# A change to a kernel

A Trainium2 kernel in raw Bass. Each change is traced through the code before it is run; then its result is given, and at the end why.

## The inputs

From the reference program:

~~~python
kernel_name = 'mk_adaln_attn_ffn_d1_seqx_r8_ba4d8b'
~~~

The reference program's inputs, by name, type and shape:

~~~text
x: float32 [8, 128, 512]
itok_B_0_23: int32 [8]
itok_B_4_50: int32 [8]
L0_cond_W: float32 [512, 512]
L0_cond_b: float32 [512]
L0_cond_lora_As: float32 [32, 512, 16]
L0_cond_lora_Bs: float32 [32, 16, 512]
L0_attn_scales_q: float32 [4, 4096]
L0_attn_scales_k: float32 [4, 1024]
L0_attn_scales_v: float32 [4, 1024]
L0_attn_scales_o: float32 [32, 512]
L0_attn_qw_q: int32 [512, 4096]
L0_attn_qw_k: int32 [512, 1024]
L0_attn_qw_v: int32 [512, 1024]
L0_attn_qw_o: int32 [4096, 512]
L0_cond2_A: float32 [64, 512, 16]
L0_cond2_B: float32 [64, 16, 512]
L0_ffn_gamma: float32 [512]
L0_ffn_beta: float32 [512]
L0_ffn_w1: float32 [512, 512]
L0_ffn_b1: float32 [512]
L0_ffn_w3: float32 [512, 512]
L0_ffn_b3: float32 [512]
~~~

## The kernel

This version passes the check below. Parts that the changes do not touch are left out, as marked.

~~~python
import concourse.bass as bass
from concourse import mybir
from contextlib import ExitStack
import numpy as np
F32 = mybir.dt.float32
F32R = mybir.dt.float32r
BF16 = mybir.dt.bfloat16
F16 = mybir.dt.float16
I32 = mybir.dt.int32
ALU = mybir.AluOpType
ACT = mybir.ActivationFunctionType
AX = mybir.AxisListType
P = 128
B = 8
D = 512
T = B * P
C = D // P
NH, NKV = 32, 8
REP = NH // NKV
R = 16
HALF = T // 2
HB = B // 2
ZERO = 8.0
SCALE = float(1.0 / np.sqrt(np.float32(P)))
MASKED = -3.0e38
MAGIC = 12582912.0
HALF_ZERO = 1536.0
# ... lines 28 to 33 stand in the diff
def shape_constants():
    t = np.zeros((P, K_END), np.float32)
    t[:, K_ID:K_ID + P] = np.eye(P, dtype=np.float32)
    inv = (np.float32(1.0) / np.power(np.float32(10000.0), np.arange(0, P, 2, dtype=np.float32) / np.float32(P)))
    ang = (np.arange(P, dtype=np.float32)[None, :] * inv.astype(np.float32)[:, None]).astype(np.float32)
    t[:, K_COS:K_COS + P] = np.concatenate([np.cos(ang), np.cos(ang)], 0)
    t[:, K_SIN:K_SIN + P] = np.concatenate([-np.sin(ang), np.sin(ang)], 0)
    t[:, K_TRI:K_TRI + P] = np.where(np.arange(P)[:, None] >= np.arange(P)[None, :], 0.0, MASKED)
    t[:, K_ONE:K_ONE + P] = 1.0
    t[:, K_BLK:K_BLK + B] = np.arange(P)[:, None] // R == np.arange(B)[None, :]
    t[:, K_MAG] = HALF_MAGIC
    t[:, K_PAR:K_PAR + 2] = np.arange(P)[:, None] // R % 2 == np.arange(2)[None, :]
    return t
def build(nc, x, ids_a, ids_b, W, bias, lora_a, lora_b, sc_q, sc_k, sc_v, sc_o, qw_q, qw_k, qw_v, qw_o,
# ... lines 48 to 50 left out
    with ctx:
        ctx.enter_context(nc.allow_non_contiguous_dma(reason="a bias of 512 values, one per partition"))
        def sb(name, shape, dt=F32):
            return ctx.enter_context(nc.sbuf_tensor(name, shape, dt))
        def sem(name):
            return ctx.enter_context(nc.semaphore(name))
        consts = sb("consts", [P, K_END])
        ident, ones = consts[:, K_ID:K_ID + P], consts[:, K_ONE:K_ONE + P]
        tri = consts[:, K_TRI:K_TRI + P]
        cos, sin = consts[:, K_COS:K_COS + P], consts[:, K_SIN:K_SIN + P]
        low_mask = consts[:, K_BLK:K_BLK + B]
        magic = consts[:, K_MAG:K_MAG + 1]
        parity = consts[:, K_PAR:K_PAR + 2]
        ident_b = sb("ident_b", [P, P], BF16)
        ident_h = sb("ident_h", [P, P], F16)
# ... lines 66 to 79 stand in the diff
        kT = sb("kT", [P, T])
        qT = sb("qT", [P, 2, T])
        v_now = sb("v_now", [P, B, P])
        raw_q = sb("raw_q", [P, 2, HALF])
        raw_k = sb("raw_k", [P, 2, HALF])
        raw_v = sb("raw_v", [P, 2, HALF])
        swap_q = sb("swap_q", [P, 2, HALF])
        swap_k = sb("swap_k", [P, 2, HALF])
        rope_c = sb("rope_c", [P, 2, HALF])
        rope_s = sb("rope_s", [P, 2, HALF])
        probs = sb("probs", [P, 2, 2, HALF])
        probsT = sb("probsT", [P, 2, HALF])
        so_cols = sb("so_cols", [P, NH, C])
        so_now = sb("so_now", [P, 2, C])
        sc_cols = sb("sc_cols", [P, NH + 2 * NKV, C])
        sc_now = sb("sc_now", [P, 4, C])
        negmax = sb("negmax", [P, 2, HB])
# ... lines 97 to 102 stand in the diff
        ff_row = sb("ff_row", [P, 2, D])
        rows = sb("rows", [P, 3, D])
        w_q = sb("w_q", [P, 4, D], BF16)
        y_qT = sb("y_qT", [P, 2, 2, C, P], BF16)
        WT = sb("WT", [P, C, D])
        low_bT = sb("low_bT", [P, C, P])
        low_aT = sb("low_aT", [P, D])
        low_gT = sb("low_gT", [P, D])
        low_sum = sb("low_sum", [P, 2])
        squares = sb("squares", [P, HB])
        b3_col = sb("b3_col", [P, C])
        v_flat = v_now[:, :, :].rearrange("p b n -> p (b n)")
        eight = [stage[:, b, :] for b in range(4)] + [raw_v[:, 0, :], raw_v[:, 1, :], v_flat[:, 0:D], v_flat[:, D:2 * D]]
        x_nat = eight
        W_nat = [raw_q[:, 0, :], raw_q[:, 1, :], raw_k[:, 0, :], raw_k[:, 1, :]]
        lA = qT[:, 0, 0:C * P].rearrange("p (c n) -> p c n", c=C)
        lB = qT[:, 0, C * P:C * P + D]
        nA = qT[:, 1, 0:C * P].rearrange("p (c n) -> p c n", c=C)
        nB = qT[:, 1, C * P:C * P + D]
        uT = raw_v[:, 0, 0:2 * P]
# ... lines 123 to 129 left out
        q_flat = qT[:, :, :].rearrange("p a (b i) -> p (a b) i", i=D)
        y_ln = eight
        resid = [q_flat[:, b, :] for b in range(4)] + [WT[:, b, :] for b in range(4)]
        y_tmp, y_h, y_g = (raw_q, raw_k), rope_c, rope_s
        y_out = [t[:, f, :] for t in (probsT, swap_q, swap_k, probs[:, 1, :, :]) for f in range(2)]
        ids = sb("ids", [1, 2, B], I32)
        stats = sb("stats", [P, B, 6])
        moments = sb("moments", [P, B, 2])
        var = sb("var", [P, B])
        std = sb("std", [P, B])
        rstd = sb("rstd", [P, 3, B])
        y_max = sb("y_max", [P, 2, B])
        y_scale = sb("y_scale", [P, 2, B])
        y_inv = sb("y_inv", [P, 2, B])
        pair = [ctx.enter_context(nc.psum_tensor(f"pair{n}", [P, 2, HALF], F32)) for n in range(3)]
        flow = [ctx.enter_context(nc.psum_tensor(f"flow{n}", [P, HALF], F32)) for n in range(2)]
        banks = [pair[n // 2][:, n % 2, :] for n in range(6)] + [flow[0][:, :], flow[1][:, :]]
        d_const, d_la, d_na, d_bias = sem("d_const"), sem("d_la"), sem("d_na"), sem("d_bias")
        d_w = [sem(f"d_w{n}") for n in range(C)]
        d_x = [sem(f"d_x{b}") for b in range(B)]
        d_tables = sem("d_tables")
        d_ids = sem("d_ids")
        d_sc, d_rows = sem("d_sc"), sem("d_rows")
        d_ff = [sem(f"d_ff{k}") for k in range(2 * C)]
        d_wk, d_wv, d_wq, d_wo = sem("d_wk"), sem("d_wv"), sem("d_wq"), [sem("d_wo0"), sem("d_wo1")]
        d_out = [sem("d_out0"), sem("d_out1")]
        consts_made, dve_own = sem("consts_made"), sem("dve_own")
        xT_done, xT_act, xT_dve = sem("xT_done"), sem("xT_act"), sem("xT_dve")
# ... lines 158 to 164 stand in the diff
        lowT_done, lowT_kept = sem("lowT_done"), sem("lowT_kept")
        early_proj, early_first, early_added = sem("early_proj"), sem("early_first"), sem("early_added")
        early_swap_q, early_swap_k = sem("early_swap_q"), sem("early_swap_k")
        early_cos, early_sin, early_scales = sem("early_cos"), sem("early_sin"), sem("early_scales")
        step_done, act_drained, dve_drained = sem("step_done"), sem("act_drained"), sem("dve_drained")
        swapped_q, swapped_k = sem("swapped_q"), sem("swapped_k")
        q_cos, q_sin, q_roped = sem("q_cos"), sem("q_sin"), sem("q_roped")
        k_cos, k_sin, k_roped = sem("k_cos"), sem("k_sin"), sem("k_roped")
        wk_made, wv_made, wq_made, wo_made = sem("wk_made"), sem("wv_made"), sem("wq_made"), sem("wo_made")
        q_scale_set, k_scale_set, v_scale_set = sem("q_scale_set"), sem("k_scale_set"), sem("v_scale_set")
        vT_done, v_kept = sem("vT_done"), sem("v_kept")
# ... lines 176 to 197 left out
        Q, K, V, O = "q", "k", "v", "o"
# ... lines 199 to 247 left out
        STRIP = 2 * R
        STRIPS = [slice(STRIP * q, STRIP * q + STRIP) for q in range(HB)]
        def lora_place(b):
            a = STRIP * (b % HB) + R * (b // HB)
            return slice(a, a + R)
# ... lines 253 to 256 left out
        RESID = [banks[3], banks[7]] + [banks[4]] * (B - 2)
        LATE_OUT = 4
        def turned_rows(m, b):
            return banks[3 if m and b < B - 1 else 1][:, 0:C * P // 2].bitcast(F16)
        def layer_bank(m, b):
            return banks[((5, 5), (6, 7))[m][b % 2]]
        def rounded_rows(m, b):
            return y_tmp[m][:, b % 2, :].bitcast(F16).rearrange("p (n h) -> p n h", h=2)[:, :, 0]
# ... lines 265 to 277 left out
        half = [slice(0, HALF), slice(HALF, T)]
        def linear_bank(k):
            return banks[k]
        def early_bank(u, j):
            return banks[(j % 2, j, (j + 2) % 4)[(u == 2, u < 2, u == 3).index(True)]]
        def raw(kind):
            return {K: raw_k, V: raw_v}.get(kind, raw_q)
        def early_home(kind, f):
            return raw_v[:, 1, :] if kind == Q and f else raw(kind)[:, f, :]
        def flat(ap):
            return ap.rearrange("p f n -> p (f n)")
# ... lines 289 to 298 left out
        def _(sp):
            for m, chosen in enumerate((ids_a, ids_b)):
                sp.dma_start(ids[0:1, m, :], chosen.unsqueeze(0)).then_inc(d_ids, 16)
            for c in range(C):
                sp.dma_start(W_nat[c], W[seq(c), :]).then_inc(d_w[c], 16)
            sp.wait_ge(d_ids, 32)
            for b in range(B):
                ia = sp.value_load(ids[0:1, 0, b:b + 1], min_val=0, max_val=lora_a.shape[0] - 1)
                sp.dma_start(lA[:, :, lora_place(b)],
                             lora_a[bass.ds(ia, 1), :, :].rearrange("a (c p) r -> p (a c) r", p=P)).then_inc(d_la, 16)
                sp.dma_start(lB[lora_place(b), :],
                             lora_b[bass.ds(ia, 1), :, :].rearrange("a r o -> (a r) o")).then_inc(d_la, 16)
            def load_kv(g):
                wait(sp, wk_made, g)
                wait(sp, wv_made, g)
                for j, (w, landed) in enumerate(((qw_k, d_wk), (qw_v, d_wv))):
                    sp.dma_start(wkv_i[:, j, :, :], w[:, bass.ds(g * P, P)].rearrange("(c p) n -> p c n", p=P)).then_inc(landed, 16)
# ... lines 316 to 324 left out
            for b in range(B):
                ib = sp.value_load(ids[0:1, 1, b:b + 1], min_val=0, max_val=low_a.shape[0] - 1)
                sp.dma_start(nA[:, :, b * R:(b + 1) * R],
                             low_a[bass.ds(ib, 1), :, :].rearrange("a (c p) r -> p (a c) r", p=P)).then_inc(d_na, 16)
                sp.dma_start(nB[b * R:(b + 1) * R, :],
# ... lines 330 to 332 left out
            def swap_half(kind, u, f, *before):
                into, done = (swap_k, early_swap_k) if kind == K else (swap_q, early_swap_q)
# ... lines 335 to 337 left out
                for a, b in ((0, P // 2), (P // 2, 0)):
                    sp.dma_start(into[a:a + P // 2, f, :], early_home(kind, f)[b:b + P // 2, :]).then_inc(done, 16)
            def swap(into, source, done):
                for a, b in ((0, P // 2), (P // 2, 0)):
                    sp.dma_start(into[a:a + P // 2, :, :], source[b:b + P // 2, :, :]).then_inc(done, 16)
# ... lines 343 to 352 left out
            swap(swap_q, raw_q, swapped_q)
            def body(g, first, last, loads=True):
                for h in range(REP):
# ... lines 356 to 360 left out
                    if present(h, (Q, 3), first, last):
                        sp.wait_ge(dve_drained, drains_by(g, h, (Q, 3), first, last))
                        wait(sp, q_sin, 2 * n + 2)
                        swap(swap_q, raw_q, swapped_q)
                    if h == 1 and not last:
# ... lines 366 to 369 left out
                        swap(swap_k, raw_k, swapped_k)
# ... lines 371 to 375 left out
            for b in range(B):
# ... lines 377 to 381 left out
            for s in d_out:
                sp.wait_ge(s, 16 * (B // 2))
        @block.gpsimd
        def _(pool):
            pool.wait_ge(d_x[1], 16)
            for b in range(HB, B):
                pool.dma_start(x_nat[b], x[b, :, :]).then_inc(d_x[b], 16)
            pool.dma_start(sc_nat[:, 0:P], sc_q.rearrange("g (h n) -> (g h) n", n=P)).then_inc(d_sc, 16)
            for j, s in enumerate((sc_k, sc_v)):
                pool.dma_start(sc_nat[0:C * NKV, (1 + j) * P:(2 + j) * P],
                             s.rearrange("g (h n) -> (g h) n", n=P)).then_inc(d_sc, 16)
            pool.dma_start(so_nat, sc_o).then_inc(d_sc, 16)
# ... lines 394 to 400 stand in the diff
            pool.tensor_copy(so_now[:, 0:1, :], so_cols[:, 0:1, :]).then_inc(so_set, 1)
            def early_part(table, source, into, f, done):
                pool.tensor_tensor(per_seq(into[:, f, :]), per_seq(source), on_each_seq(table), ALU.mult).then_inc(done, 1)
            def early_add(count, f, target, parts, done):
                pool.wait_ge(early_cos, count)
                pool.wait_ge(early_sin, count)
                pool.tensor_tensor(target[:, half[f]], parts[0][:, f, :], parts[1][:, f, :], ALU.add).then_inc(done, 1)
            pool.wait_ge(early_added, 3)
            pool.wait_ge(ffq_made, 4)
            early_part(cos, raw_k[:, 0, :], k_turned, 0, early_cos)
            pool.wait_ge(early_swap_k, 32)
# ... lines 412 to 418 left out
            early_add(2, 0, qT[:, 0, :], (rope_c, rope_s), q_roped)
            pool.wait_ge(early_added, 9)
            early_part(cos, raw_k[:, 1, :], k_turned, 1, early_cos)
# ... lines 422 to 428 left out
            early_add(4, 1, qT[:, 0, :], (rope_c, rope_s), q_roped)
            copy_scale(0, 2, q_scale_set)
            def body(g, first, last):
                for h in range(REP):
                    n = REP * g + h
                    ahead = not (last and h == 3)
                    def q_part(table, source, into, ready, done, f):
                        pool.wait_ge(*ready)
                        wait(pool, q_roped, 2 * n + f + 1)
                        pool.tensor_tensor(per_seq(into[:, f, :]), per_seq(source[:, f, :]), on_each_seq(table), ALU.mult).then_inc(done, 1)
                    def q_cosine(f):
                        ready = (early_added, 15) if first and h == 0 else (dve_drained, drains_by(g, h - 1, (Q, 3), first, last))
                        q_part(cos, raw_q, rope_c, ready, q_cos, f)
                    def q_sine(f):
                        q_part(sin, swap_q, rope_s, (swapped_q, 32 * n + 32), q_sin, f)
                    def q_add(f):
                        pool.wait_ge(q_cos, 2 * n + f + 1)
                        pool.wait_ge(q_sin, 2 * n + f + 1)
                        pool.tensor_tensor(qT[:, (h + 1) % 2, half[f]], rope_c[:, f, :], rope_s[:, f, :], ALU.add).then_inc(q_roped, 1)
                    def k_cosine(f):
                        pool.wait_ge(swapped_k, 32 * g + 32)
                        pool.tensor_tensor(per_seq(raw_k[:, f, :]), per_seq(raw_k[:, f, :]), on_each_seq(cos), ALU.mult).then_inc(k_cos, 1)
                    def k_sine(f):
                        pool.wait_ge(swapped_k, 32 * g + 32)
                        pool.tensor_tensor(per_seq(swap_k[:, f, :]), per_seq(swap_k[:, f, :]), on_each_seq(sin), ALU.mult).then_inc(k_sin, 1)
                    def k_add(f):
# ... lines 455 to 457 left out
                        pool.tensor_tensor(kT[:, half[f]], raw_k[:, f, :], swap_k[:, f, :], ALU.add).then_inc(k_roped, 1)
                    def normalise(f):
                        pool.wait_ge(inv_done, 2 * n + f + 1)
                        pr = per_seq(probs[:, 0, f, :])
                        pool.tensor_tensor(pr, pr, rowinv[:, f, :].unsqueeze(2).broadcast_to([P, HB, P]), ALU.mult).then_inc(probs_done, 1)
# ... lines 463 to 500 left out
            pool.tensor_tensor(low_gT[:, :], low_aT[:, :], rows[:, 0, :], ALU.mult).then_inc(low_scaled, 1)
            pool.tensor_copy(ident_h[:, :], ident).then_inc(half_made, 1)
            def add_bias(b):
                pool.wait_ge(ff_scaled[0], b + 1)
                pool.tensor_tensor(y_h[:, b % 2, :], y_h[:, b % 2, :], rows[:, 2, :], ALU.add).then_inc(b1_added, 1)
            def add_residual(b):
                pool.wait_ge(ff_scaled[1], b + 1)
                pool.wait_ge(res_kept, b + 1)
                pool.tensor_tensor(y_out[b], probs[:, 0, b % 2, :], resid[b], ALU.add).then_inc(out_made, 1)
# ... lines 510 to 522 left out
        def _(act):
            act.dma_start(consts[:, 0:P], const_dram[:, 0:P]).then_inc(d_const, 16)
            for b in range(HB):
                act.dma_start(x_nat[b], x[b, :, :]).then_inc(d_x[b], 16)
# ... lines 527 to 530 left out
            act.activation(std[:, 0:1], ident[:, 0:1], ACT.Exp).then_inc(table_set, 1)
            def keep_x(b, bank):
                act.wait_ge(xT_done, b + 1)
                act.activation(accT[:, :, seq(b)], bank.rearrange("p (c n) -> p c n", c=C), ACT.Copy).then_inc(xT_act, 1)
            for k in range(C):
                load_ff(k)
                keep_x(k, banks[k])
            def keep_weights(k):
                m, oc = k // C, k % C
                act.wait_ge(ffT_done, k // 2 + 1)
                act.activation(ffT[:, m, :, oc * P:(oc + 2) * P].rearrange("p c (k n) -> p c k n", k=2),
                               banks[7 - k // 2 % 2].bitcast(BF16).rearrange("p (k c n) -> p c k n", k=2, c=C),
                               ACT.Copy).then_inc(ffT_kept, 1)
# ... lines 544 to 550 stand in the diff
                m, c = k // C, k % C
                act.wait_ge(ff_top, k + 1)
                act.activation(w_nat[k], w_nat[k], ACT.Identity, bias=magic, scale=ff_inv[:, m, c:c + 1]).then_inc(ff_rounded, 1)
            def take_weights(k):
                act.wait_ge(ff_clipped, k + 1)
                act.activation(w_rounded[k], w_nat[k], ACT.Copy, bias=-HALF_MAGIC).then_inc(ffq_made, 1)
            keep_x(4, banks[4])
            keep_x(6, banks[6])
            act.wait_ge(d_tables, 16)
            round_weights(0)
            for k in range(4):
                round_weights(k + 1)
                take_weights(k)
            def dequant(dst, src, made):
                act.activation(dst, src, ACT.Copy, bias=-ZERO).then_inc(made, 1)
            def dequant_kv(g, j):
                landed, made = ((d_wk, wk_made), (d_wv, wv_made))[j]
                act.wait_ge(landed, 16 * g + 16)
                dequant(wkv[:, j, :, :], wkv_i[:, j, :, :], made)
            def dequant_q(g, slot):
                act.wait_ge(d_wq, 16 * g + 16)
                dequant(wq[:, slot % 2, :, :], wq_i[:, :, slot * P:(slot + 1) * P], wq_made)
            def early(kind, u, f, n=0):
                act.wait_ge(early_proj, 4 * u + 1)
                act.activation(early_home(kind, f), early_bank(u, 0), ACT.Copy,
                               scale=sc_now[:, scale_slot(kind, n), 0:1]).then_inc(early_first, 1)
            def early_wide(kind, u, into, n=0):
                act.wait_ge(early_proj, 4 * u + 1)
                act.activation(flat(raw(kind)[:, :, :]), flat(into[:, :, :]), ACT.Copy,
                               scale=sc_now[:, scale_slot(kind, n), 0:1]).then_inc(early_first, 1)
            def exps(n, f, bank):
                act.wait_ge(negmax_done, 2 * n + f + 1)
                for b in range(HB):
                    e = act.activation(probs[:, 0, f, seq(b)], bank[:, seq(b)], ACT.Exp,
                                       bias=negmax[:, f, b:b + 1], accum_out=rowsum[:, f, b:b + 1])
                e.then_inc(exp_done, 1)
            keep_weights(0)
# ... lines 588 to 594 stand in the diff
            take_weights(5)
            dequant_kv(0, 0)
            dequant_q(0, 0)
            round_weights(7)
            take_weights(6)
            act.wait_ge(early_scales, 3)
            take_weights(7)
            early(K, 0, 0)
            keep_weights(4)
            keep_weights(6)
            dequant_kv(0, 1)
            dequant_q(0, 1)
# ... lines 607 to 629 left out
            def body(g, first, last):
                for h in range(REP):
                    n = REP * g + h
                    def drain_first(kind, n):
                        act.wait_ge(step_done, steps_by(g, h, (kind, 0), first, last))
                        act.activation(flat(raw(kind)[:, :, :]), flat(pair[pair_of(h, (kind, 0), last)][:, :, :]), ACT.Copy,
                                       scale=sc_now[:, scale_slot(kind, h), 0:1]).then_inc(act_drained, 1)
# ... lines 637 to 647 left out
                    def keep_upper_context(f):
                        act.wait_ge(pv_done, 2 * n + f + 1)
                        act.activation(ctx_hi[:, h % 2, half[f]], flow[f][:, :], ACT.Copy).then_inc(ctx_kept, 1)
# ... lines 651 to 696 left out
            act.activation(low_sum[:, 1:2], low_sum[:, 0:1], ACT.Copy, scale=-1.0 / D).then_inc(low_mean, 1)
            act.wait_ge(low_mean, 1)
            act.activation(low_aT[:, :], low_aT[:, :], ACT.Identity, bias=low_sum[:, 1:2]).then_inc(low_centred, 1)
            act.activation(std[:, 0:1], ident[:, 0:1], ACT.Sqrt).then_inc(table_set, 1)
            act.wait_ge(d_rows, 64)
            for c in range(C):
                act.wait_ge(lowh_done, HB * (c + 1))
                act.activation(accT[:, c, :], accT[:, c, :], ACT.Identity, bias=b3_col[:, c:c + 1]).then_inc(b3_added, 1)
            for k in range(HB, B):
# ... lines 706 to 709 left out
            act.activation(y_inv[:, 1, 0:1], ident[:, 0:1], ACT.Gelu).then_inc(table_set, 1)
# ... lines 711 to 713 left out
            def keep_yT(m, b):
                act.wait_ge(yT_done[m], b + 1)
                act.activation(y_qT[:, m, b % 2, :, :], turned_rows(m, b).rearrange("p (c n) -> p c n", c=C),
                               ACT.Copy, bias=-HALF_ZERO).then_inc(yT_kept[m], 1)
            def round_rows(m, b):
                act.wait_ge(top_found[m], b + 1)
                src = y_g[:, b % 2, :] if m else y_ln[b]
                act.activation(y_tmp[m][:, b % 2, :], src, ACT.Identity, bias=magic,
                               scale=y_inv[:, m, b:b + 1]).then_inc(rounded[m], 1)
# ... lines 723 to 776 left out
        def _(dve):
            own = [0]
            def link(ins):
                own[0] += 1
                ins.then_inc(dve_own, 1)
                dve.wait_ge(dve_own, own[0])
            dve.memset(ffT[:, 0, 0, :], 0.0).then_inc(blank_made, 1)
            dve.wait_ge(d_const, 16)
            dve.tensor_copy(ident_b[:, :], ident).then_inc(consts_made, 1)
            def find_scale(k):
                m, c = k // C, k % C
                src, scale, inv = w_nat[k], ff_scale[:, m, c:c + 1], ff_inv[:, m, c:c + 1]
                dve.wait_ge(d_ff[k], 16)
                link(dve.tensor_reduce(inv, src, AX.X, ALU.max, apply_absolute_value=True))
                link(dve.tensor_scalar(scale, inv, 1.0 / QMAX, TINY, ALU.mult, ALU.max))
                dve.reciprocal(inv, scale).then_inc(ff_top, 1)
                dve.tensor_scalar(diag[:, m, seq(c)], ident, scale, None, ALU.mult).then_inc(diag_made, 1)
            def clip_weights(k):
                dve.wait_ge(ff_rounded, k + 1)
                dve.tensor_scalar(w_nat[k], w_nat[k], HALF_MAGIC + QMAX, HALF_MAGIC - QMAX, ALU.min, ALU.max).then_inc(ff_clipped, 1)
# ... lines 797 to 805 stand in the diff
                for j in range(2):
                    a = P + C * NKV * j
                    dve.tensor_copy(sc_cols[:, NH + NKV * j:NH + NKV * (j + 1), :],
                                    banks[6][:, a:a + C * NKV].rearrange("p (g h) -> p h g", g=C)).then_inc(scT_kept, 1)
                a = P + 2 * C * NKV
                dve.tensor_copy(so_cols[:, :, :], banks[6][:, a:a + C * NH].rearrange("p (c h) -> p h c", c=C)).then_inc(scT_kept, 1)
            def keep_lora_rows():
# ... lines 813 to 843 stand in the diff
            def early_groups(kind, u, f, n=0):
                into = early_home(kind, f)
                dve.wait_ge(early_first, u + 1)
                for j in range(1, C):
                    dve.wait_ge(early_proj, 4 * u + j + 1)
                    if j > 1:
                        dve.wait_ge(early_added, 3 * u + j - 1)
                    dve.scalar_tensor_tensor(out=into, in0=early_bank(u, j), scalar=sc_now[:, scale_slot(kind, n), j:j + 1], in1=into,
                                             op0=ALU.mult, op1=ALU.add).then_inc(early_added, 1)
            def early_wide(kind, u, pairs, n=0, then=None):
                into = flat(raw(kind)[:, :, :])
                dve.wait_ge(early_first, u + 1)
                for j in range(1, C):
                    dve.wait_ge(early_proj, 4 * u + j + 1)
                    if j > 1:
                        dve.wait_ge(early_added, 3 * u + j - 1)
                    dve.scalar_tensor_tensor(out=into, in0=flat(pairs[j][:, :, :]), scalar=sc_now[:, scale_slot(kind, n), j:j + 1],
                                             in1=into, op0=ALU.mult, op1=ALU.add).then_inc(early_added, 1)
                    if then:
                        then(j)
            def maxima(n, f, last_head=False):
                dve.wait_ge(scores_done, 2 * n + f + 1)
                dve.tensor_reduce(negmax[:, f, :], per_seq(score_bank(f, last_head)), AX.X, ALU.max, negate=True).then_inc(negmax_done, 1)
# ... lines 867 to 874 stand in the diff
            early_wide(V, 5, V_PAIRS)
            maxima(0, 1)
            def body(g, first, last):
                for h in range(REP):
                    n = REP * g + h
                    def inverse(f):
                        dve.wait_ge(exp_done, 2 * n + f + 1)
                        dve.reciprocal(rowinv[:, f, :], rowsum[:, f, :]).then_inc(inv_done, 1)
                    def drain(kind, j):
                        if not present(h, (kind, j), first, last):
                            return
# ... lines 886 to 891 left out
                        into = flat(raw(kind)[:, :, :])
                        dve.scalar_tensor_tensor(out=into, in0=flat(pair[pair_of(h, (kind, j), last, first)][:, :, :]),
                                                 scalar=sc_now[:, scale_slot(kind, h), j:j + 1], in1=into,
                                                 op0=ALU.mult, op1=ALU.add).then_inc(dve_drained, 1)
                    def add_output(c):
# ... lines 897 to 904 left out
                        dve.scalar_tensor_tensor(out=a, in0=flat(pair[pair_of(h, (O, c), last, first)][:, :, :]),
                                                 scalar=so_now[:, (h if c == 0 else h - 1) % 2, c:c + 1],
                                                 in1=a, op0=ALU.mult, op1=ALU.add).then_inc(dve_drained, 1)
                    def split_context(f):
                        dve.wait_ge(ctx_kept, 2 * n + f + 1)
                        dve.tensor_tensor(ctx_lo[:, h % 2, half[f]], flow[f][:, :], ctx_hi[:, h % 2, half[f]],
                                          ALU.subtract).then_inc(ctx_split, 1)
# ... lines 912 to 937 left out
                    if last and h == 0:
                        dve.tensor_reduce(low_sum[:, 0:1], low_aT[:, :], AX.X, ALU.add).then_inc(low_summed, 1)
# ... lines 940 to 949 left out
            for i, c in enumerate(range(1, C)):
# ... lines 951 to 953 left out
                dve.scalar_tensor_tensor(out=a, in0=flat(pair[TAIL_PAIR[c]][:, :, :]), scalar=so_now[:, (NH - 1) % 2, c:c + 1],
                                         in1=a, op0=ALU.mult, op1=ALU.add).then_inc(dve_drained, 1)
            dve.wait_ge(lowh_done, HB * C)
            dve.tensor_tensor(low_h.rearrange("p (j n) -> p j n", j=2), flow[0][:, 0:2 * P].rearrange("p (j n) -> p j n", j=2),
                              parity.unsqueeze(2).broadcast_to([P, 2, P]), ALU.mult).then_inc(lowh_kept, 1)
# ... lines 959 to 964 left out
            for b in evens:
                ins = dve.bn_aggr(moments[:, b, :], stats[:, b, :])
                if b == evens[-1]:
                    link(ins)
            by_parity = var[:, :].rearrange("p (q j) -> p j q", j=2)
            dve.tensor_scalar(by_parity[:, 0, :], moments[:, :, 1].rearrange("p (q j) -> p j q", j=2)[:, 0, :], EPS, None, ALU.add)
            dve.wait_ge(squares_done, HB)
            link(dve.tensor_scalar(by_parity[:, 1, :], squares[:, :], 1.0 / D, EPS, ALU.mult, ALU.add))
            dve.tensor_scalar(rstd[:, 2, :], var[:, :], 0.5, None, ALU.mult).then_inc(var_done, 1)
            dve.wait_ge(std_done, 1)
            link(dve.reciprocal(rstd[:, 0, :], std[:, :]))
            link(dve.tensor_tensor(rstd[:, 1, :], rstd[:, 0, :], rstd[:, 0, :], ALU.mult))
            link(dve.tensor_tensor(rstd[:, 1, :], rstd[:, 1, :], rstd[:, 2, :], ALU.mult))
            link(dve.tensor_scalar(rstd[:, 1, :], rstd[:, 1, :], -1.0, 1.5, ALU.mult, ALU.add))
            link(dve.tensor_tensor(rstd[:, 0, :], rstd[:, 0, :], rstd[:, 1, :], ALU.mult))
            dve.wait_ge(d_rows, 64)
            def norm(b):
                dve.wait_ge(scaled_done, b + 1)
                dve.scalar_tensor_tensor(out=y_ln[b], in0=SCALED[b], scalar=rstd[:, 0, LOW_ORDER[b]:LOW_ORDER[b] + 1], in1=rows[:, 1, :],
                                         op0=ALU.mult, op1=ALU.add).then_inc(ln_done, 1)
            def find_top(m, b):
# ... lines 986 to 989 left out
                top = y_max[:, m, b:b + 1]
                link(dve.tensor_reduce(top, y_g[:, b % 2, :] if m else y_ln[b], AX.X, ALU.max, apply_absolute_value=True))
                link(dve.tensor_scalar(y_scale[:, m, b:b + 1], top, 1.0 / QMAX, TINY, ALU.mult, ALU.max))
                dve.reciprocal(y_inv[:, m, b:b + 1], y_scale[:, m, b:b + 1]).then_inc(top_found[m], 1)
            def scale_product(m, b):
# ... lines 995 to 1000 left out
                dve.scalar_tensor_tensor(out=out, in0=layer_bank(m, b), scalar=y_scale[:, m, b:b + 1],
                                         in1=ff_row[:, m, :], op0=ALU.mult, op1=ALU.mult).then_inc(ff_scaled[m], 1)
            def add_residual(b):
                dve.wait_ge(ff_scaled[1], b + 1)
                dve.wait_ge(res_kept, b + 1)
                dve.tensor_tensor(y_out[b], probs[:, 0, b % 2, :], resid[b], ALU.add).then_inc(out_late, 1)
# ... lines 1007 to 1051 left out
        def _(pe):
# ... lines 1053 to 1056 left out
            def turn_x(b, bank):
                pe.wait_ge(d_x[b], 16)
                if b >= C:
                    pe.wait_ge(WT_dve, b - C + 1)
                for c in range(C):
                    mm = pe.transpose(bank[:, seq(c)], x_nat[b][:, seq(c)], ident)
# ... lines 1063 to 1071 left out
            def turn_W(o):
                pe.wait_ge(d_w[o], 16)
                for c in range(C):
                    mm = pe.transpose(banks[4 + o][:, seq(c)], W_nat[o][:, seq(c)], ident)
                mm.then_inc(WT_done, 1)
            def turn_scales():
                pe.wait_ge(xT_act, 6)
                pe.wait_ge(d_sc, 64)
                pe.transpose(banks[6][:, 0:P], sc_nat[:, 0:P], ident)
                for j in range(2):
                    a = P + C * NKV * j
                    pe.transpose(banks[6][:, a:a + C * NKV], sc_nat[0:C * NKV, (1 + j) * P:(2 + j) * P],
                                 ident[0:C * NKV, 0:C * NKV])
                for c in range(C):
                    a = P + 2 * C * NKV + NH * c
                    mm = pe.transpose(banks[6][:, a:a + NH], so_nat[:, seq(c)], ident[0:NH, 0:NH])
# ... lines 1088 to 1097 left out
            def linear(k):
                f, o = k // C, k % C
                for c in range(C):
                    pe.matmul(linear_bank(k), WT[:, c, seq(o)], accT[:, c, half[f]], start=(c == 0), stop=(c == C - 1))
            def linear_lora(f):
                pe.wait_ge(u_kept, 1)
                for s in range(HB):
                    wait(pe, strips_done, C * (HB * f + s))
                    for o in range(C):
                        q = (o + s) % HB
                        mm = pe.matmul(linear_bank(C * f + o)[:, seq(q)], lB[STRIPS[q], seq(o)], uT[STRIPS[q], seq(f)],
                                       start=False, stop=True, skip_group_check=True)
                        mm.then_inc(strips_done, 1)
            def linear_part(k, b):
                pe.wait_ge(WT_dve, k + 1)
                pe.wait_ge(xT_act, max(b, k) + 1)
                for c in range(C):
                    pe.matmul(linear_bank(k)[:, seq(b)], WT[:, c, seq(k)], accT[:, c, seq(b)],
# ... lines 1116 to 1128 left out
            linear_part(0, 2)
            linear_part(1, 2)
            linear_part(0, 3)
            linear_part(1, 3)
            for b in range(HB, B):
                turn_x(b, banks[b])
            linear(2)
            linear(3)
            turn_scales()
            pe.wait_ge(xT_dve, 2)
            pe.wait_ge(consts_made, 2)
# ... lines 1140 to 1147 stand in the diff
                    freed, count = {2: ((early_first, 2), (early_added, 4), (early_first, 3), (early_added, 7)),
                                    3: ((ffrow_kept, 1), (ffrow_kept, 2), (early_added, 8), (early_added, 9))}.get(
                                        u, ((early_first, u),) + ((early_added, 3 * (u - 1) + 1), (early_added, 3 * (u - 1) + 2), (early_added, 3 * (u - 1) + 3)))[j]
                    wait(pe, freed, count)
                    if u == 2:
                        pe.wait_ge(lo_made, C + j + 1)
                    w = {K: wkv[:, 0, j, :], V: wkv[:, 1, j, :]}.get(kind)
                    if w is None:
                        w = wq[:, n, j, :]
                    pe.matmul(early_bank(u, j), w, h_hi[:, j, half[f]], start=True, stop=False)
                    pe.matmul(early_bank(u, j), w, h_lo[:, j, half[f]], start=False, stop=True).then_inc(early_proj, 1)
            def scores(f, par, bank, masked=False):
                if not masked:
                    pe.matmul(bank, ident_b[:, :], on_each_seq(tri_b[:, :]), start=True, stop=False)
                for b in range(HB):
                    t = seq(HB * f + b)
                    mm = pe.matmul(bank[:, seq(b)], qT[:, par, t], kT[:, t], start=False, stop=(b == HB - 1), skip_group_check=masked)
                mm.then_inc(scores_done, 1)
            def turn_values(f, bank):
                for b in range(HB):
                    mm = pe.transpose(bank[:, seq(b)], raw_v[:, f, seq(b)], ident)
                mm.then_inc(vT_done, 1)
            def double_step(into, w, upper, lower):
                for f in range(2):
                    pe.matmul(into[:, f, :], w, upper[:, half[f]], start=True, stop=False)
                    mm = pe.matmul(into[:, f, :], w, lower[:, half[f]], start=False, stop=True)
                mm.then_inc(step_done, 1)
            def early_wide(kind, j, into):
                w = wkv[:, 1, j, :] if kind == V else wq[:, 1, j, :]
                for f in range(2):
                    pe.matmul(into[:, f, :], w, h_hi[:, j, half[f]], start=True, stop=False)
                    mm = pe.matmul(into[:, f, :], w, h_lo[:, j, half[f]], start=False, stop=True)
                mm.then_inc(early_proj, 1)
            linear(4)
            linear(5)
            pe.wait_ge(lo_made, C)
            pe.wait_ge(wk_made, 1)
            early_project(K, 0, 0)
            turn_weights(4)
            turn_weights(6)
            pe.wait_ge(wq_made, 1)
            early_project(Q, 1, 0)
            pe.wait_ge(ffT_kept, 4)
            linear(6)
            linear(7)
            linear_lora(1)
            pe.wait_ge(diag_made, 2 * C)
            for m in range(2):
                pe.wait_ge(early_added, 5 + m)
                pe.matmul(banks[2 + m], ones, diag[:, m, :], start=True, stop=True).then_inc(ffrow_done, 1)
# ... lines 1198 to 1212 left out
            for j in range(3):
                pe.wait_ge(early_added, 13 + j)
                early_wide(V, j, V_PAIRS[j])
                if j == 0:
                    pe.wait_ge(d_na, 16 * 2 * B)
                    for c in range(C):
                        mm = pe.transpose(banks[7][:, seq(c)], nB[:, seq(c)], ident)
# ... lines 1220 to 1223 left out
            for c in range(C):
                mm = pe.transpose(banks[6][:, seq(c)], nA[:, c, :], ident)
# ... lines 1226 to 1234 left out
            def body(g, first, last):
                for h in range(REP):
# ... lines 1237 to 1246 left out
                    def project(kind, j):
# ... lines 1248 to 1252 left out
                        w = {Q: wq[:, h % 2, j, :], K: wkv[:, 0, j, :], V: wkv[:, 1, j, :]}[kind]
                        free_pair(kind, j)
                        double_step(pair[pair_of(h, (kind, j), last, first)], w, h_hi[:, j, :], h_lo[:, j, :])
# ... lines 1256 to 1264 left out
                    def turn_probs(f):
# ... lines 1266 to 1268 left out
                        for b in range(HB):
                            mm = pe.transpose(flow[f][:, seq(b)], probs[:, 0, f, seq(b)], ident)
# ... lines 1271 to 1366 left out
            def turn_residual(b):
# ... lines 1368 to 1375 left out
                for c in range(C):
                    mm = pe.transpose(RESID[b][:, seq(c)], accT[:, c, seq(LOW_ORDER[b])], ident)
                mm.then_inc(resT_done, 1)
            def turn_rows(m, b):
# ... lines 1380 to 1382 left out
                if m == 1 and b == B - 1:
                    pe.wait_ge(yT_kept[0], B)
# ... lines 1385 to 1457 left out
def kernel(**inputs):
# ... lines 1459 to 1466 left out
    out = nc.dram_tensor("out", (B, P, D), F32, kind="ExternalOutput").ap()
# ... lines 1468 to 1470 left out
~~~

## The check

Each version is built for the chip and then run in the instruction-level simulator with its race detector on. The run must end, and the outputs must be finite and agree with the reference within bounds. A version can fail by a data race, a semaphore race, a deadlock, NaN or inf, wrong values, a read of memory that it has not written, or a refusal by the build. The simulator fills memory that was never written with NaN and refuses most reads of bytes that still belong to an earlier tile.

## Change 1, to the kernel above

~~~diff
--- before.py
+++ after.py
@@ -28,6 +28,10 @@
 HALF_MAGIC = MAGIC + 26112.0
 QMAX = 127.0
 EPS = 1e-5
+PEAK_X, PEAK_W, PEAK_BIAS, PEAK_A, PEAK_B, N_PEAKS = 0, 1, 2, 3, 4, 5
+BOUND_LEAST, BOUND_MOST = 2.0 ** -100, 2.0 ** 126
+EXPONENT_BITS = 0x7F800000
+UNIT_OF_BOUND = 2.0 ** -14
 TINY = 1e-8
 K_ID, K_COS, K_SIN, K_TRI, K_ONE, K_BLK = 0, P, 2 * P, 3 * P, 4 * P, 5 * P
 K_MAG, K_PAR, K_END = K_BLK + B, K_BLK + B + 1, K_BLK + B + 3
@@ -66,14 +70,15 @@
         tri_b = sb("tri_b", [P, P], BF16)
         lora_parity = sb("lora_parity", [P, 2])
         accT = sb("accT", [P, C, T])
-        h_hi = sb("h_hi", [P, C, T], F32R)
-        h_lo = sb("h_lo", [P, C, T], F32R)
+        h_hi = sb("h_hi", [P, C, T], F16)
+        h_lo = sb("h_lo", [P, C, T], F16)
+        h_scaled = sb("h_scaled", [P, C, HALF])
         ctx_hi = sb("ctx_hi", [P, 2, T], F32R)
         ctx_lo = sb("ctx_lo", [P, 2, T], F32R)
         wkv_i = sb("wkv_i", [P, 2, C, P], I32)
-        wkv = sb("wkv", [P, 2, C, P], F32R)
+        wkv = sb("wkv", [P, 2, C, P], F16)
         wq_i = sb("wq_i", [P, C, REP * P], I32)
-        wq = sb("wq", [P, 2, C, P], F32R)
+        wq = sb("wq", [P, 2, C, P], F16)
         wo_i = sb("wo_i", [P, 2, D], I32)
         wo = sb("wo", [P, 2, D], F32R)
         stage = sb("stage", [P, 4, HALF])
@@ -97,6 +102,14 @@
         rowsum = sb("rowsum", [P, 2, HB])
         rowinv = sb("rowinv", [P, 2, HB])
         bias_col = sb("bias_col", [P, C])
+        bias_gained = sb("bias_gained", [P, C])
+        x_peaks, W_peaks = sb("x_peaks", [P, 3]), sb("W_peaks", [P, 2])
+        peaks = sb("peaks", [P, N_PEAKS])
+        peak_diag = sb("peak_diag", [N_PEAKS, N_PEAKS])
+        peak_top = sb("peak_top", [N_PEAKS, 1])
+        tops = sb("tops", [P, N_PEAKS])
+        bound = sb("bound", [P, 1])
+        unit, gain = sb("unit", [P, 1]), sb("gain", [P, 1])
         ffT = sb("ffT", [P, 2, C, D], BF16)
         ff_scale = sb("ff_scale", [P, 2, C])
         ff_inv = sb("ff_inv", [P, 2, C])
@@ -158,7 +171,10 @@
         WT_done, WT_dve = sem("WT_done"), sem("WT_dve")
         scT_done, scT_kept = sem("scT_done"), sem("scT_kept")
         u_done, u_kept, strips_done = sem("u_done"), sem("u_kept"), sem("strips_done")
-        hi_made, lo_made = sem("hi_made"), sem("lo_made")
+        h_gained, hi_made, lo_made = sem("h_gained"), sem("hi_made"), sem("lo_made")
+        peaks_made, peaks_turned = sem("peaks_made"), sem("peaks_turned")
+        tops_made, tops_spread = sem("tops_made"), sem("tops_spread")
+        gain_made, scales_in_unit = sem("gain_made"), sem("scales_in_unit")
         ff_top, ff_rounded, ff_clipped = sem("ff_top"), sem("ff_rounded"), sem("ff_clipped")
         ffq_made, ffT_done, ffT_kept = sem("ffq_made"), sem("ffT_done"), sem("ffT_kept")
         diag_made, ffrow_done, ffrow_kept = sem("diag_made"), sem("ffrow_done"), sem("ffrow_kept")
@@ -394,7 +410,7 @@
             pool.dma_start(bias_col[:, :], bias.rearrange("(c p) -> p c", p=P)).then_inc(d_bias, 16)
             def copy_scale(slot, column, made):
                 pool.tensor_copy(sc_now[:, slot:slot + 1, :], sc_cols[:, bass.ds(column, 1), :]).then_inc(made, 1)
-            pool.wait_ge(scT_kept, 4)
+            pool.wait_ge(scales_in_unit, 1)
             copy_scale(2, NH, early_scales)
             copy_scale(3, NH + NKV, early_scales)
             pool.tensor_copy(sc_now[:, 0:2, :], sc_cols[:, 0:2, :]).then_inc(early_scales, 1)
@@ -544,7 +560,10 @@
             def keep_upper(k):
                 f, c = k // C, k % C
                 act.wait_ge(strips_done, C * (HB * f + HB - 1) + c + 1)
-                act.activation(h_hi[:, c, half[f]], linear_bank(k), ACT.Identity, bias=bias_col[:, c:c + 1]).then_inc(hi_made, 1)
+                if f:
+                    act.wait_ge(lo_made, c + 1)
+                act.activation(h_scaled[:, c, :], linear_bank(k), ACT.Identity, bias=bias_gained[:, c:c + 1],
+                               scale=gain[:, 0:1]).then_inc(h_gained, 1)
             for k in range(C, 2 * C):
                 load_ff(k)
             def round_weights(k):
@@ -588,7 +607,7 @@
             round_weights(5)
             take_weights(4)
             keep_weights(2)
-            act.wait_ge(d_bias, 16)
+            act.wait_ge(gain_made, 1)
             for k in range(C):
                 keep_upper(k)
             round_weights(6)
@@ -797,9 +816,48 @@
             def keep_x(b, bank):
                 dve.wait_ge(xT_done, b + 1)
                 dve.tensor_copy(accT[:, :, seq(b)], bank.rearrange("p (c n) -> p c n", c=C)).then_inc(xT_dve, 1)
+            def peak(into, source, *landed):
+                for w in landed:
+                    dve.wait_ge(w, 16)
+                return dve.tensor_reduce(into, source, AX.X, ALU.max, apply_absolute_value=True)
+            def peak_of_weights(i):
+                peak(W_peaks[:, i:i + 1], flat((raw_q, raw_k)[i][:, :, :]), d_w[2 * i], d_w[2 * i + 1])
+            def peaks_of_x():
+                peak(x_peaks[:, 0:1], stage[:, :, :].rearrange("p b n -> p (b n)"), *d_x[0:HB])
+            def peaks_of_late_x():
+                peak(x_peaks[:, 1:2], flat(raw_v[:, :, :]), d_x[4], d_x[5])
+                link(peak(x_peaks[:, 2:3], v_flat, d_x[6], d_x[7]))
+                peak(peaks[:, PEAK_X:PEAK_X + 1], x_peaks[:, :])
+                peak(peaks[:, PEAK_W:PEAK_W + 1], W_peaks[:, :])
+                peak(peaks[:, PEAK_BIAS:PEAK_BIAS + 1], bias_col[:, :], d_bias)
+            def peaks_of_adapters():
+                dve.wait_ge(d_la, 16 * 2 * B)
+                peak(peaks[:, PEAK_A:PEAK_B + 1], qT[:, 0, :].rearrange("p (m n) -> p m n", m=2)).then_inc(peaks_made, 1)
+            def spread_tops():
+                dve.wait_ge(peaks_turned, 1)
+                link(dve.tensor_reduce(peak_top[:, :], banks[5][0:N_PEAKS, 0:P], AX.X, ALU.max))
+                dve.tensor_scalar(peak_diag[:, :], ident[0:N_PEAKS, 0:N_PEAKS], peak_top[:, 0:1], None, ALU.mult).then_inc(tops_made, 1)
+            def make_gain():
+                def top(n):
+                    return tops[:, n:n + 1]
+                dve.wait_ge(tops_spread, 1)
+                link(dve.tensor_copy(tops[:, :], banks[5][:, P:P + N_PEAKS]))
+                link(dve.tensor_scalar(bound[:, :], top(PEAK_A), top(PEAK_B), 2.0 * R, ALU.mult, ALU.mult))
+                link(dve.tensor_scalar(bound[:, :], bound[:, :], top(PEAK_W), top(PEAK_X), ALU.add, ALU.mult))
+                link(dve.tensor_scalar(bound[:, :], bound[:, :], float(D), top(PEAK_BIAS), ALU.mult, ALU.add))
+                link(dve.tensor_scalar(bound[:, :], bound[:, :], BOUND_MOST, BOUND_LEAST, ALU.min, ALU.max))
+                link(dve.tensor_scalar(bound[:, :].bitcast(I32), bound[:, :].bitcast(I32), EXPONENT_BITS, None, ALU.bitwise_and))
+                link(dve.tensor_scalar(unit[:, :], bound[:, :], UNIT_OF_BOUND, None, ALU.mult))
+                link(dve.reciprocal(gain[:, :], unit[:, :]))
+                dve.tensor_scalar(bias_gained[:, :], bias_col[:, :], gain[:, 0:1], None, ALU.mult).then_inc(gain_made, 1)
+                dve.wait_ge(scT_kept, 4)
+                by_column = sc_cols[:, :, :].rearrange("p h c -> p (h c)")
+                dve.tensor_scalar(by_column, by_column, unit[:, 0:1], None, ALU.mult).then_inc(scales_in_unit, 1)
             for c in range(C):
                 dve.wait_ge(WT_done, c + 1)
                 dve.tensor_copy(WT[:, :, seq(c)], banks[4 + c].rearrange("p (c n) -> p c n", c=C)).then_inc(WT_dve, 1)
+                if c in (1, 2):
+                    peak_of_weights(c - 1)
             def keep_scales():
                 dve.wait_ge(scT_done, 1)
                 dve.tensor_scalar(sc_cols[:, 0:NH, :], banks[6][:, 0:P].rearrange("p (g h) -> p h g", g=C), SCALE, None, ALU.mult).then_inc(scT_kept, 1)
@@ -813,31 +871,46 @@
                 dve.wait_ge(u_done, HB)
                 dve.tensor_tensor(uT.rearrange("p (j n) -> p j n", j=2), banks[4][:, 0:2 * P].rearrange("p (j n) -> p j n", j=2),
                                   lora_parity[:, :].unsqueeze(2).broadcast_to([P, 2, P]), ALU.mult).then_inc(u_kept, 1)
-            def keep_rest(k):
+            def make_upper(k):
+                f, c = k // C, k % C
+                dve.wait_ge(h_gained, k + 1)
+                dve.tensor_copy(h_hi[:, c, half[f]], h_scaled[:, c, :]).then_inc(hi_made, 1)
+            def make_lower(k):
                 f, c = k // C, k % C
                 dve.wait_ge(hi_made, k + 1)
-                dve.scalar_tensor_tensor(out=h_lo[:, c, half[f]], in0=linear_bank(k), scalar=bias_col[:, c:c + 1],
-                                         in1=h_hi[:, c, half[f]], op0=ALU.add, op1=ALU.subtract).then_inc(lo_made, 1)
+                dve.tensor_tensor(h_lo[:, c, half[f]], h_scaled[:, c, :], h_hi[:, c, half[f]], ALU.subtract).then_inc(lo_made, 1)
+            def split_half(f):
+                make_upper(C * f)
+                for k in range(C * f, C * f + C):
+                    if k < C * f + C - 1:
+                        make_upper(k + 1)
+                    make_lower(k)
             dve.wait_ge(d_tables, 16)
             dve.tensor_scalar(lora_parity[:, :], parity, 2.0, None, ALU.mult).then_inc(mask_made, 1)
             dve.tensor_copy(tri_b[:, :], consts[:, K_TRI:K_TRI + P]).then_inc(consts_made, 1)
             dve.wait_ge(mask_made, 1)
             find_scale(0)
+            peaks_of_x()
             keep_x(5, banks[5])
             keep_x(7, banks[7])
             find_scale(1)
-            for k in range(2, 5):
+            for k in range(2, 4):
                 clip_weights(k - 2)
                 find_scale(k)
+            peaks_of_late_x()
+            clip_weights(2)
+            find_scale(4)
             clip_weights(3)
+            keep_scales()
+            peaks_of_adapters()
             find_scale(5)
-            keep_scales()
+            spread_tops()
+            keep_lora_rows()
+            make_gain()
             clip_weights(4)
-            keep_lora_rows()
             find_scale(6)
             clip_weights(5)
-            for k in range(C):
-                keep_rest(k)
+            split_half(0)
             find_scale(7)
             clip_weights(6)
             clip_weights(7)
@@ -867,8 +940,7 @@
             dve.wait_ge(early_scales, 3)
             early_groups(K, 0, 0)
             early_groups(Q, 1, 0)
-            for k in range(C, 2 * C):
-                keep_rest(k)
+            split_half(1)
             early_groups(K, 2, 1)
             early_groups(Q, 3, 1)
             early_wide(Q, 4, Q_PAIRS, n=1, then=lambda j: maxima(0, 0) if j == 1 else None)
@@ -1140,8 +1212,12 @@
             turn_weights(0)
             pe.wait_ge(d_la, 16 * 2 * B)
             lora_rows()
+            pe.wait_ge(peaks_made, 1)
+            pe.transpose(banks[5][0:N_PEAKS, 0:P], peaks[:, :], ident).then_inc(peaks_turned, 1)
             pe.wait_ge(scT_kept, 4)
             turn_weights(2)
+            pe.wait_ge(tops_made, 1)
+            pe.matmul(banks[5][:, P:P + N_PEAKS], ones[0:N_PEAKS, :], peak_diag[:, :], start=True, stop=True).then_inc(tops_spread, 1)
             linear_lora(0)
             def early_project(kind, u, f, n=0):
                 for j in range(C):
~~~

### Trace

1. The hunks in order.
- Constants: peak indices 0 to 4, the bound limits, an exponent mask and 2^-14.
- Buffers: `h_hi`, `h_lo`, `wkv`, `wq` become F16. `h_scaled` [P,4,512] F32 is new.
- Small tiles: `bias_gained`, `x_peaks`, `W_peaks`, `peaks`, `peak_diag`, `peak_top`, `tops`, `bound`, `unit`, `gain`.
- Semaphores: `h_gained`, `peaks_made`, `peaks_turned`, `tops_made`, `tops_spread`, `gain_made`, `scales_in_unit`.
- Pool: the scale copies wait on `scales_in_unit`.
- ACT: `keep_upper` writes `h_scaled` from `linear_bank(k)` with gain and bias. The wait on `d_bias` becomes one on `gain_made`.
- DVE: peak reductions over W, x, bias and adapters, then `spread_tops`, `make_gain`, `make_upper`, `make_lower`, `split_half`, and a new order of the early work.
- PE: a transpose into `banks[5][0:5, 0:P]` and a matmul into `banks[5][:, P:P+5]`, both before `linear_lora(0)`.

2. Space. `h_hi` and `h_lo` each fall from 16 KiB to 8 KiB per partition. `wkv` and `wq` each fall from 4 KiB to 2 KiB. `h_scaled` adds 8 KiB and the small tiles add well under 2 KiB. The total shrinks.

3. Numbers. `bound` becomes A·B·32, then (that + W)·X, then ·512 + bias. That bounds |Wx + 2B(Ax) + b|, since the low rank sum has 16 terms and the mask carries the factor 2. Masking to the exponent gives 2^e ≤ bound < 2^(e+1). `unit` is 2^(e-14), so |h/unit| < 2^15, inside fp16. Two fp16 parts keep about 22 bits, and the dequantised integers less 8 should be exact. The factor comes back through `sc_cols` times `unit`, while `so_cols` stays unscaled. The bitwise step uses I32 views with an integer immediate. The Trainium skill's page on DVE scalar operands says bit-vector mode passes raw bits, so the mask is exact if the builder encodes the integer raw. No fault in the arithmetic.

4. First writers of the peak inputs. `raw_q` and `raw_k` are covered by `d_w[0..3]`. `stage` is covered by `d_x[0..3]`, `raw_v` by `d_x[4]`, `d_x[5]`, and `v_flat` by `d_x[6]`, `d_x[7]`. `qT[:, 0, :]` is exactly lA (512) plus lB (512), and 16 loads times 16 equal the 256 awaited on `d_la`. `bias_col` is covered by `d_bias`. All are written before read. `uT` overwrites part of `raw_v`, but later on the same DVE queue and behind the `link` in `peaks_of_late_x`, whose wait covers the read of `raw_v` issued before it. The homes of `w_nat`, `sc_nat` and `so_nat` and the body of `load_ff` are left out, so an alias with `stage` cannot be judged.

5. DVE read after write. `x_peaks[:, 2:3]` is linked before `peaks` reads `x_peaks`; the earlier columns were issued before it on a strict FIFO engine. `peak_top`, `tops`, `bound`, `unit` and `gain` are each linked before their reader. `sc_cols` is awaited by `scT_kept` 4. These close.

6. Is there a deadlock in the new order? `keep_scales` needs `turn_scales`, whose printed waits are on `xT_act` 6 and `d_sc`, neither fed by the new work. `peaks_made` comes after `clip_weights(3)`, which needs ACT round 3, which needs `find_scale(3)`: earlier. `turn_weights(2)` would need weights 2 and 3 taken: `clip_weights(3)` precedes `peaks_made`, and ACT's `round_weights(4)` before `take_weights(3)` needs `find_scale(4)`, also earlier. `tops_made` needs only `peaks_turned`, and `make_gain` needs `tops_spread`. `gain_made` then frees ACT's `keep_upper(0..3)`. `clip_weights(5)` ahead of `split_half(0)` needs `round_weights(5)`, which ACT issues before it waits for the gain. No cycle appears in the printed waits.

7. `h_scaled` reuse. `keep_upper(4)` waits `lo_made` 1 and overwrites column 0; `make_lower(0)` and the earlier `make_upper(0)` have finished. For k=7 it waits `lo_made` 4. In `split_half(0)`, upper 0, upper 1, lower 0, upper 2, lower 1, upper 3, lower 2, lower 3 each wait `h_gained` k+1 or `hi_made` k+1. Closed. Banks 0 to 3 are reused by `early_project(K, 0, 0)` after `lo_made` 4, which implies `h_gained` 4 and so ACT's reads.

8. Bank 5 on entry. The x transpose for b=5 went there and was drained by `keep_x(5, banks[5])`. PE has `pe.wait_ge(xT_dve, 2)` ahead of the new transpose, so that reuse is ordered. The transpose out is [5,128] from [128,5] with a full identity, and the tops matmul has K=5 from partition 0; both shapes are legal. DVE's read of `banks[5][0:5, 0:P]` waits `peaks_turned`, and PE's next write there waits `tops_made`, whose producer follows that linked read. That pair is ordered.

9. Bank 5 on exit. DVE reads it once more: `link(dve.tensor_copy(tops[:, :], banks[5][:, P:P + N_PEAKS]))`, after `dve.wait_ge(tops_spread, 1)`. What keeps PE from writing bank 5 before that read ends? PE issues, in order:
- `pe.matmul(banks[5][:, P:P + N_PEAKS], ...).then_inc(tops_spread, 1)`
- `linear_lora(0)`
- function definitions
- `linear(4)`
- `linear(5)`
- `pe.wait_ge(lo_made, C)`

`linear(5)` has f=1, o=1 and writes all 512 columns of `linear_bank(5)` = `banks[5]`, including columns 128 to 132, with `start=True` on c=0. `linear` is printed whole and has no wait.

10. Does `linear_lora(0)` supply the order? Its waits are `u_kept` 1 and its own `strips_done`. `u_kept` is raised by `keep_lora_rows()`, which DVE issues before `make_gain()`: spread_tops, keep_lora_rows, make_gain. So `u_kept` = 1 says nothing about the later copy. `strips_done` is raised by PE itself in `linear_lora`. `linear(4)` adds none. `tops_spread` goes from PE to DVE, so it orders only the copy's start. The first PE wait fed by a DVE step after the copy is `lo_made` C, which stands after `linear(5)`.

11. Could an older order cover it? Before the change bank 5 had no reader at this point other than `keep_x(5)`, so `linear(5)` needed no wait then. The 16 strip matmuls and `linear(4)` usually give the copy time to finish, but that is timing and not order. The Trainium skill's PSUM page says two engines on one bank and quadrant must be guarded by semaphore, and that a TensorE write against a VectorE read there raises a collision. Here the very bytes overlap as well.

12. Remaining places. Pool's `so_now` copy follows the wait on `scales_in_unit`, which implies `scT_kept` 4. Bank 6 still waits `scT_kept` 4 before `turn_weights(2)`. Half 1 banks are now read by ACT only, and `early_project` for u=2 still waits `lo_made` C+j+1. No further fault shows.

13. Weighing. The arithmetic, the space and the waits hold as printed. The one open pair is DVE's copy of `tops` out of `banks[5]` against PE's `linear(5)` into the same columns. No semaphore orders it on any schedule, so a race detector would meet it before any value could go wrong. The forecast is a data race on PSUM bank 5.

Verdict before the run: it fails with a data race (chance of passing: 9 in 100).

### Result

The version failed with a data race.

~~~text
PsumBankConflict: PSUM bank conflict (core 0): PE WRITE(pair2) and the earlier DVE READ(pair2) both use PSUM bank 5, partitions 0-31, and nothing orders them: the earlier instruction is DVE instruction #55 and engine PE is only synchronized with DVE instructions through #54.
Prior Instruction I-1934 : DVE TensorCopy wait:S[tops_spread]>=1 out=[dt.float32@tops_set:[[5, 128], [1, 5]]] in=[dt.float32@pair2_set+640:[[1024, 128], [1, 5]]]  update:S[dve_own]++1
Current Instruction I-3074 :  PE Matmult out=[dt.float32@pair2_set+512:[[1024, 128], [1, 512]]] in=[dt.float32@accT_set+512:[[4096, 128], [1, 512]], dt.float32@WT_set+128:[[2048, 128], [1, 128]]] start_tensor_calc=True stop_tensor_calc=False tile_size=(128, 128) tile_position=(0, 0) 
~~~

## Trying a fix

Steps 9 and 10 found this fault. The message's DVE instruction #55 is the copy of `banks[5][:, P:P + N_PEAKS]` into `tops`; the PE Matmult is `linear(5)` on `pair2`. PE is ordered only through DVE #54, likely the one behind `u_kept`; it needs a wait fed after the copy: `gain_made`.

~~~diff
--- before.py
+++ after.py
@@ -1256,4 +1256,5 @@
                 mm.then_inc(early_proj, 1)
             linear(4)
+            pe.wait_ge(gain_made, 1)
             linear(5)
             pe.wait_ge(lo_made, C)
~~~

`gain_made` rises once, after the linked copy of `tops`, so its wait orders that read before `linear(5)`. No cycle arises: between `tops_spread` and `gain_made` DVE needs only `u_kept`'s own input, from `lora_rows()` issued earlier on PE, and its own links. `linear(4)` touches bank 4, whose DVE read `u_kept` covers. The remaining risk is a second fault that this one hid, in left-out users of `stage`, or in the fp16 numbers. Chance of passing: 85 in 100.

The patched version passed the check.

The pass confirms that `gain_made` orders the read before `linear(5)` without a deadlock, and no second fault showed; the patched version was not run on a chip. It cures the fault, but `linear(5)` can no longer overlap the rest of the gain arithmetic. Issuing `keep_lora_rows()` after `make_gain()` would also order the pair, through `u_kept`, untested. That #54 belongs to `u_kept` was guessed, and marked likely.

## Why change 1 failed

The Trainium skill's PSUM page asks for a semaphore between different engines on one bank and quadrant. Before the change no DVE read stood here after the `keep_x(5)` drain, which `xT_dve` 2 covers.

The fault could also show on a chip (not run). That page gives a collision error and wrong read data if the accesses overlap. A late copy could also take product values as peaks and spoil the gain.

The trace in hindsight. The forecast was right. Steps 9 and 10 decided it: `tops_spread` orders the copy's start, and "`u_kept` = 1 says nothing about the later copy".

Step 6 rests partly on left-out lines, in what `turn_weights(2)` "would need", and step 4 leaves the `w_nat`, `sc_nat` and `so_nat` homes open. The patched version keeps these parts, so its pass settles both doubts for the simulator only.

To carry over. When a change borrows a PSUM bank for a small side result, look for an order between the borrower's last access and the next access by another engine to the same bank and quadrant. Where a semaphore gives that order, check that its increment comes from that last access or from an instruction ordered after it, not from one before it.
